# A change to a kernel

A Trainium2 kernel in raw Bass. Each change is traced through the code before it is run; then its result is given, and at the end why.

## The inputs

The reference program's inputs, by name, type and shape:

~~~text
x: float32 [64, 32, 128]
ctx_1024: float32 [64, 257, 128]
L0_xattn_wq: float32 [128, 1024]
L0_xattn_wk: float32 [128, 1024]
L0_xattn_wv: float32 [128, 1024]
L0_xattn_wo: float32 [1024, 128]
L0_xattn_bo: float32 [128]
L0_xattn_w1: float32 [128, 512]
L0_xattn_b1: float32 [512]
L0_xattn_w2: float32 [512, 128]
L0_xattn_b2: float32 [128]
L0_xattn_ln1_g: float32 [128]
L0_xattn_ln1_b: float32 [128]
L0_xattn_ln2_g: float32 [128]
L0_xattn_ln2_b: float32 [128]
L0_attn_Wq: float32 [8, 16, 128, 64]
L0_attn_bq: float32 [8, 16, 64]
L0_attn_Wk: float32 [8, 16, 128, 64]
L0_attn_bk: float32 [8, 16, 64]
L0_attn_Wv: float32 [8, 16, 128, 64]
L0_attn_bv: float32 [8, 16, 64]
L0_attn_Wo: float32 [8, 1024, 128]
L0_attn_bo: float32 [8, 128]
L0_attn_ln1_s: float32 [8, 128]
L0_attn_ln1_b: float32 [8, 128]
L0_attn_W1: float32 [8, 128, 512]
L0_attn_b1: float32 [8, 512]
L0_attn_W2: float32 [8, 512, 128]
L0_attn_b2: float32 [8, 128]
L0_attn_ln2_s: float32 [8, 128]
L0_attn_ln2_b: float32 [8, 128]
L0_ffn_w_gate: float32 [512, 128]
L0_ffn_w_up: float32 [512, 128]
L0_ffn_w_down: float32 [128, 512]
L1_xattn_Wq: float32 [128, 128]
L1_xattn_Wk: float32 [128, 128]
L1_xattn_Wv: float32 [128, 128]
L1_xattn_Wp: float32 [128, 128]
L1_xattn_focusing_factor: float32 []
L1_attn_Wq: float32 [128, 128]
L1_attn_Wk: float32 [128, 128]
L1_attn_Wv: float32 [128, 128]
L1_ffn_router_w: float32 [128, 8]
L1_ffn_gate_proj: float32 [8, 128, 352]
L1_ffn_up_proj: float32 [8, 128, 352]
L1_ffn_down_proj: float32 [8, 352, 128]
~~~

## The kernel

This version passes the check below. Parts that the changes do not touch are left out, as marked.

~~~python
from contextlib import ExitStack, contextmanager
import numpy as np
import concourse.bass as bass
from concourse import mybir
P = 128
B, S, D = 64, 32, 128
TOK = B * S
HALF = TOK // 2
BANK = 512
F32 = mybir.dt.float32
BF16 = mybir.dt.bfloat16
F32R = mybir.dt.float32r
ACT = mybir.ActivationFunctionType
ALU = mybir.AluOpType
AX_X = mybir.AxisListType.X
# ... lines 16 to 35 left out
def wait_past(eng, sem, value):
    if isinstance(value, int) and value <= 0:
        return
    eng.wait_ge(sem, value)
# ... lines 40 to 43 left out
class Chain:
    def __init__(self, eng, sem, base=0):
        self.eng, self.sem, self.base, self.n = eng, sem, base, 0
    def done(self, ins):
        ins.then_inc(self.sem, 1)
        self.n += 1
        self.eng.wait_ge(self.sem, self.base + self.n)
def bcast(ap, n):
    return ap.unsqueeze(2).broadcast_to([ap.shape[0], ap.shape[1], n])
def by_batch(ap):
    return ap.rearrange("p (b s) -> p b s", s=S)
def layernorm_all(nc, sems, ones, eps, src, dst, psum, tmp, loads=None):
    mean_ready, centred, squared, var_ready, rstd_ready, chain, done = sems
    parts = TOK // BANK
# ... lines 58 to 104 left out
def l0_attention(nc, x_in, consts, layers_dram):
    with ExitStack() as ctx:
        def sb(name, shape, dt=F32):
            return ctx.enter_context(nc.sbuf_tensor("a_" + name, shape, dt))
        sem = ctx.enter_context(semaphores(nc, "a_"))
        ones, eps5, eps6 = consts["mean"], consts["eps5"], consts["eps6"]
        tile_q, tile_k, tile_v, tile_t = (ctx.enter_context(nc.psum_tensor(f"a_ps{i}", [P, HALF], F32))
# ... lines 112 to 134 left out
        q_ready, k_ready, v_ready = sem("q_ready"), sem("k_ready"), sem("v_ready")
# ... lines 136 to 165 left out
        with nc.Block() as block:
# ... lines 167 to 174 left out
                def project(n, par, half, u, part):
                    tile, free, ready = ((tile_q, q_parts, q_ready), (tile_k, k_feat, k_ready),
                                         (tile_v, kv_prod, v_ready))[part]
                    wait_past(pe, free, n)
                    for j in range(2):
                        t0 = half * HALF + j * BANK
                        last = nc.tensor.matmul(bank(tile, j), col(par, part * HK + u * P, P),
                                                x[:, t0:t0 + BANK], start=True, stop=True)
                    last.then_inc(ready, 1)
# ... lines 184 to 333 left out
            def _(act):
# ... lines 335 to 366 left out
                def gelu_hidden(v, par):
                    wait_ahead(act, w2_done, v)
                    for c, tile in enumerate(UP_TILES):
                        act.wait_ge(hid_ready, 4 * v + c + 1)
                        nc.scalar.activation(hid[:, c, :], tile[:, :], ACT.Gelu_apprx_tanh,
                                             bias=bias(par, C_BF1 + c)).then_inc(hid_gelu, 1)
# ... lines 373 to 421 left out
                def tail_alone(v, par):
# ... lines 423 to 431 left out
                    def gelu_out_part(j):
                        wait_ahead(act, wo_done, v + 1 + j)
                        nc.scalar.activation(bank(g, j), bank(tile_t, j), ACT.Gelu_apprx_tanh,
                                             bias=bias(par, C_BO)).then_inc(gelu_done, 1)
                    def gelu_hidden_part(j):
                        for c in range(FCH):
                            act.wait_ge(hid_ready, 4 * v + 4 * j + c + 1)
                            nc.scalar.activation(bank(hid[:, c, :], j), bank(LAST_UP_TILES[c], j), ACT.Gelu_apprx_tanh,
                                                 bias=bias(par, C_BF1 + c)).then_inc(hid_gelu, 1)
                    def gelu_down_part(j):
                        wait_ahead(act, normed, 2 * v + 1 + j)
                        wait_ahead(act, w2_done, v + 1 + j)
                        nc.scalar.activation(bank(g, j), bank(tile_t, j), ACT.Gelu_apprx_tanh,
                                             bias=bias(par, C_BF2)).then_inc(gelu_done, 1)
# ... lines 446 to 468 left out
            def _(dve):
# ... lines 470 to 604 left out
                def tail_alone(v, par):
                    parts = [slice(j * BANK, (j + 1) * BANK) for j in range(2)]
# ... lines 607 to 643 left out
TILES = TOK // P
ROUND = 1.5 * 2.0 ** 23
def l0_ffn(nc, x_in, consts, dram):
    with ExitStack() as ctx:
        def sb(name, shape, dt=F32):
            return ctx.enter_context(nc.sbuf_tensor("f_" + name, shape, dt))
        sem = ctx.enter_context(semaphores(nc, "f_"))
        ones, ident, eps5 = consts["mean"], consts["ident"], consts["eps5"]
        banks = [ctx.enter_context(nc.psum_tensor(f"f_ps{i}", [P, HALF], F32)) for i in range(4)]
        xn = sb("xn", [P, TOK])
# ... lines 654 to 659 left out
        wt = sb("wt", [P, 3, FF], BF16)
# ... lines 661 to 669 left out
        scale = sb("scale", [P, TILES])
        back = sb("back", [P, TILES])
# ... lines 672 to 679 left out
        chain, wsum_done, wsum_read = sem("chain"), sem("wsum_done"), sem("wsum_read")
# ... lines 681 to 683 left out
        with nc.Block() as block:
            @block.tensor
            def _(pe):
# ... lines 687 to 692 left out
                turned = banks[3][:, :].bitcast(BF16).rearrange("p (t c) -> p t c", c=P)
# ... lines 694 to 697 left out
            def _(act):
                act.wait_ge(xq_turned, 1)
                turned = banks[3][:, :].bitcast(BF16).rearrange("p (t c) -> p t c", c=P)
# ... lines 701 to 738 left out
        with nc.Block() as block:
            @block.tensor
            def _(pe):
# ... lines 742 to 748 left out
                with pe.Fori(0, TILES // 2) as i:
                    for b in range(2):
                        pe.wait_ge(h_quant, 2 * i + (b + 1))
                        turned = banks[2][:, b * FF:(b + 1) * FF].bitcast(BF16)
# ... lines 753 to 767 left out
            def _(act):
                with act.Fori(0, TILES // 2) as i:
                    for b in range(2):
# ... lines 771 to 773 left out
                        nc.scalar.activation(gate[:, b, :], banks[b][:, 0:FF], ACT.Silu,
                                             scale=gback[:, bass.ds(t, 1)]).then_inc(gated, 1)
# ... lines 776 to 822 left out
def pack_ffn(a):
    down = a["L0_ffn_w_down"].T.reshape(FCH, P, D).transpose(1, 0, 2).reshape(P, 1, FF)
    return {"ffnw": np.ascontiguousarray(np.concatenate(
        [a["L0_ffn_w_gate"].T.reshape(P, 1, FF), a["L0_ffn_w_up"].T.reshape(P, 1, FF), down], axis=1))}
EXPERTS = 8
# ... lines 828 to 839 left out
def l1_moe(nc, x_in, consts, dram):
    with ExitStack() as ctx:
        def sb(name, shape, dt=F32):
            return ctx.enter_context(nc.sbuf_tensor("m_" + name, shape, dt))
        sem = ctx.enter_context(semaphores(nc, "m_"))
        ones, ident, eps5 = consts["mean"], consts["ident"], consts["eps5"]
        tile_g, tile_u, tile_o, tile_w = banks = [ctx.enter_context(nc.psum_tensor(f"m_ps{i}", [P, HALF], F32))
                                                  for i in range(4)]
        xn = sb("xn", [P, TOK])
# ... lines 849 to 861 left out
        beats = sb("beats", [P, TILES, EXPERTS])
        red = sb("red", [P, TILES])
        wt = sb("wt", [EXPERTS, TOK])
# ... lines 865 to 872 left out
        scores, chain, shifted, exped = (sem(n) for n in ("scores", "chain", "shifted", "exped"))
# ... lines 874 to 932 left out
        with nc.Block() as block:
# ... lines 934 to 941 left out
            def _(pe):
# ... lines 943 to 947 left out
                def spread(k, par, half):
# ... lines 949 to 976 left out
                def down(k, par, half):
# ... lines 978 to 1039 left out
            def _(dve):
# ... lines 1041 to 1059 left out
                def down(k, par, half):
# ... lines 1061 to 1071 left out
def pack_moe(a):
    down = np.zeros((EXPERTS, 3 * P, D), np.float32)
    down[:, :EF] = a["L1_ffn_down_proj"]
    down = down.reshape(EXPERTS, 3, P, D).transpose(0, 2, 1, 3).reshape(EXPERTS, P, 3 * D)
# ... lines 1076 to 1088 left out
def l1_attention(nc, x_in, consts, dram):
    with ExitStack() as ctx:
        def sb(name, shape, dt=F32):
            return ctx.enter_context(nc.sbuf_tensor("t_" + name, shape, dt))
        sem = ctx.enter_context(semaphores(nc, "t_"))
        ones, eps5 = consts["mean"], consts["eps5"]
        xn = sb("xn", [P, TOK])
# ... lines 1096 to 1099 left out
        with ExitStack() as inner:
            def sbi(name, shape, dt=F32):
                return inner.enter_context(nc.sbuf_tensor("t_" + name, shape, dt))
# ... lines 1103 to 1111 left out
            with ExitStack() as pctx:
                banks = [pctx.enter_context(nc.psum_tensor(f"t_ps{i}", [P, HALF], F32)) for i in range(4)]
# ... lines 1114 to 1116 left out
                projected, kept, stored, spread, cleared = (sem(n) for n in ("projected", "kept", "stored", "spread", "cleared"))
# ... lines 1118 to 1154 left out
            with ExitStack() as pctx:
# ... lines 1156 to 1167 left out
                def rows_of(ap):
                    return ap[:, :].rearrange("p (n j t) -> p n j t", j=HEADS, t=2)
# ... lines 1170 to 1173 left out
                with nc.Block() as block:
# ... lines 1175 to 1204 left out
                    def _(act):
                        def exponentials(i):
                            act.wait_ge(shifted, i + 1)
                            nc.scalar.activation(prob[:, :], prob[:, :], ACT.Exp).then_inc(exped, 1)
# ... lines 1209 to 1254 left out
        with ExitStack() as pctx:
            banks = [pctx.enter_context(nc.psum_tensor(f"t_pn{i}", [P, HALF], F32)) for i in range(4)]
            mu = sb("mu", [P, B])
            y_ready, y_mean, y_centred, y_squared, y_var = (sem(n) for n in ("y_ready", "y_mean", "y_centred", "y_squared", "y_var"))
            chain, var_sum, rstd_done, out_done = (sem(n) for n in ("chain", "var_sum", "rstd_done", "out_done"))
# ... lines 1260 to 1327 left out
LGROUPS = 4
KCH = 4
U_SLOTS = ((0, 1), (0, 2))
Y_SLOTS = ((0, 1), (2, 0), (1, 2))
def q_phase(nc, sem, x_in, consts, dram, w, w_loaded, vec, q_res, qn, wvo, wk_hi, wk_lo):
    with ExitStack() as inner:
        def sbi(name, shape, dt=F32):
            return inner.enter_context(nc.sbuf_tensor("x_" + name, shape, dt))
        ones, ident, eps5, back8 = consts["mean"], consts["ident"], consts["eps5"], consts["ln256"]
        banks = [inner.enter_context(nc.psum_tensor(f"x_pa{i}", [P, HALF], F32)) for i in range(4)]
# ... lines 1338 to 1343 left out
        qs = sbi("qs", [P, 2, HALF])
# ... lines 1345 to 1352 left out
        vl = sbi("vl", [P, 2 * LGROUPS, D])
# ... lines 1354 to 1360 left out
        for k, (src, dst) in enumerate(((x_in, q_res), (q_res, xq))):
# ... lines 1362 to 1372 left out
        with nc.Block() as block:
# ... lines 1374 to 1521 left out
            def _(dve):
# ... lines 1523 to 1529 left out
                def scale(t):
# ... lines 1531 to 1572 left out
                for g in range(LGROUPS):
                    wait_past(dve, zl_ready, g - 1)
                    for half in range(2):
                        dve.wait_ge(own_ready, 2 * g + (half + 1))
                        nc.vector.tensor_tensor(s_own[:, g % 2, half, :].rearrange("p (b s) -> p b s", s=S),
                                                own_ps[g % 2][:, half * BANK:(half + 1) * BANK].rearrange("p (b s) -> p b s", s=S),
                                                bcast(w[:, X_MASK:X_MASK + 16], S), ALU.mult).then_inc(own_done, 1)
# ... lines 1580 to 1582 left out
def context_loop(nc, sem, consts, dram, w, vec, q_res, qn, wvo, wk_hi, wk_lo):
    with ExitStack() as inner:
        def sbi(name, shape, dt=F32):
            return inner.enter_context(nc.sbuf_tensor("x_" + name, shape, dt))
        def bank_of(name):
            return inner.enter_context(nc.psum_tensor("x_b_" + name, [P, BANK], F32))
# ... lines 1589 to 1627 left out
        with nc.Block() as block:
# ... lines 1629 to 1636 left out
            def _(pool):
                gb = w[:, X_G:X_G + D].unsqueeze(1).broadcast_to([P, CT, D])
                bb = w[:, X_B:X_B + D].unsqueeze(1).broadcast_to([P, CT, D])
                for j in range(pairs):
                    pool.wait_ge(x_done, j + 1)
                    for e in range(2):
                        b = 2 * j + e
                        wait_past(pool, y_ready, b - 5)
# ... lines 1645 to 1648 left out
            def _(pe):
                def turn(b):
# ... lines 1651 to 1654 left out
                    last.then_inc(turned, 1)
                def keys(b, c):
# ... lines 1657 to 1662 left out
                    last.then_inc(k_ready, 1)
# ... lines 1664 to 1670 left out
                def outputs(b, i):
# ... lines 1672 to 1674 left out
                    if i == CT - 1:
                        ins.then_inc(y_ready, 1)
# ... lines 1677 to 1725 left out
            def _(act):
                nc.scalar.preload_act_table_set(LOG_EXP)
                def inverse_std(j):
                    act.wait_ge(mv_done, j + 1)
                    nc.scalar.activation(rstd[:, :], mv[:, :, 1], ACT.Ln, bias=eps5).then_inc(rv_log, 1)
                    act.wait_ge(rv_log, j + 1)
                    nc.scalar.activation(rstd[:, :], rstd[:, :], ACT.Exp, scale=-0.5).then_inc(r_done, 1)
                def turn(b):
                    act.wait_ge(turned, b + 1)
                    wait_past(act, a_ready, CT * (b - 3))
                    nc.scalar.activation(kt_hi[:, b % 4, :], b_turn[:, 0:CT * P], ACT.Copy).then_inc(kt_high, 1)
                def square(b, c):
                    n = KCH * b + c
                    act.wait_ge(k_ready, n + 1)
                    wait_past(act, n_summed, n - 1)
                    nc.scalar.activation(sqk[:, n % 2, :], b_k[n % 2][:, :], ACT.Square).then_inc(k_squared, 1)
                def inverse_norm(b):
                    act.wait_ge(n_kept, b + 1)
                    nc.scalar.activation(rn[:, b % 4, :], rn[:, b % 4, :], ACT.Ln, scale=NORM_SCALE).then_inc(n_log, 1)
                    act.wait_ge(n_log, b + 1)
                    nc.scalar.activation(rn[:, b % 4, :], rn[:, b % 4, :], ACT.Exp, scale=-0.5, bias=back8).then_inc(rn_done, 1)
                def high(n):
                    G, r = n // 4, n % 4
                    wait_past(act, a_ready, CT * (GB * (G - 1) + 4))
                    for par in range(2):
                        act.wait_ge(u_ready, 2 * n + 2)
                        nc.scalar.activation(u_hi[:, u_quarters(G), 4 * r + par:4 * r + 4:2, :].rearrange("p q h t -> p h q t"),
                                             b_u[par][:, :].rearrange("p (h q t) -> p h q t", h=2, q=2), ACT.Copy).then_inc(u_high, 1)
                def keep(b):
                    act.wait_ge(y_ready, b + 1)
                    wait_past(act, z_ready, b // GB - 1 + b % GB // 4)
                    nc.scalar.activation(yg[:, y_slot(b), :, q_tok(b)], b_y[:, :].rearrange("p (h s) -> p h s", s=S),
                                         ACT.Copy).then_inc(y_kept, 1)
# ... lines 1759 to 1784 left out
            def _(dve):
# ... lines 1786 to 1805 left out
                def norm(b, c):
                    n = KCH * b + c
                    dve.wait_ge(k_squared, n + 1)
                    nc.vector.tensor_reduce(rn[:, b % 4, 8 * c:8 * c + 8], sqk[:, n % 2, :].rearrange("p (h d) -> p h d", d=XDH),
                                            AX_X, ALU.add).then_inc(n_summed, 1)
# ... lines 1811 to 1813 left out
                def weigh(b, i):
                    dve.wait_ge(rn_done, b + 1)
                    wait_past(dve, y_ready, b)
                    dve.wait_ge(a_ready, CT * b + i + 1)
                    nc.vector.tensor_tensor(sc[:, i, :].rearrange("p (h s) -> p h s", s=S), b_a[i][:, :].rearrange("p (h s) -> p h s", s=S),
                                            bcast(rn[:, b % 4, XH * i:XH * (i + 1)], S), ALU.mult).then_inc(sc_done, 1)
# ... lines 1820 to 1826 left out
                def add_z(G):
                    dve.wait_ge(z_ready, G + 1)
                    first, second = Y_SLOTS[G % 3]
# ... lines 1830 to 1865 left out
def l0_xattn(nc, x_in, consts, dram):
    with ExitStack() as ctx:
        def sb(name, shape, dt=F32):
            return ctx.enter_context(nc.sbuf_tensor("x_" + name, shape, dt))
        sem = ctx.enter_context(semaphores(nc, "x_"))
        ones, ident, eps5, back8 = consts["mean"], consts["ident"], consts["eps5"], consts["ln256"]
# ... lines 1872 to 1876 left out
        with ExitStack() as attn:
            def sba(name, shape, dt=F32):
                return attn.enter_context(nc.sbuf_tensor("x_" + name, shape, dt))
# ... lines 1880 to 1884 left out
        with ExitStack() as inner:
# ... lines 1886 to 1893 left out
            with ExitStack() as norm:
                banks = [norm.enter_context(nc.psum_tensor(f"x_pm{i}", [P, HALF], F32)) for i in range(4)]
                layernorm_all(nc, ln_sems, ones, eps5, q_res, xm, banks, tmp, loads=load_mlp)
# ... lines 1897 to 1900 left out
            parts = TOK // BANK
            def of(t):
                return slice(t * BANK, (t + 1) * BANK)
            with nc.Block() as block:
                @block.tensor
                def _(pe):
                    def up(t, c):
# ... lines 1908 to 1912 left out
                    def down(t, c):
# ... lines 1914 to 1920 left out
                    for t in range(parts + 1):
                        for c in range(4):
                            if t < parts:
                                up(t, c)
                            if t:
                                down(t - 1, c)
                @block.scalar
                def _(act):
                    for n in range(4 * parts):
                        act.wait_ge(h_ready, n + 1)
                        wait_past(act, o_ready, n // 4 - 1)
                        nc.scalar.activation(hid[:, n // 4 % 2, n % 4, :], h_ps[n % 4][:, :], ACT.Gelu, bias=vec(1 + n % 4)).then_inc(h_gelu, 1)
                @block.vector
                def _(dve):
                    for t in range(parts):
                        nc.vector.tensor_scalar(xm[:, of(t)], xm[:, of(t)], vec(8), vec(9), ALU.mult, ALU.add).then_inc(xm_ready, 1)
                    nc.vector.tensor_tensor(x_in[:, :], x_in[:, :], q_res[:, :], ALU.add).then_inc(x_added, 1)
                    dve.wait_ge(x_added, 1)
                    for t in range(parts):
                        dve.wait_ge(o_ready, t + 1)
                        nc.vector.scalar_tensor_tensor(out=x_in[:, of(t)], in0=o_ps[t % 2][:, :], scalar=vec(5), in1=x_in[:, of(t)],
                                                       op0=ALU.add, op1=ALU.add).then_inc(o_added, 1)
def pack_xattn0(a):
    n = lambda k: a["L0_xattn_" + k]
    rows = lambda m: m.reshape(-1, P, D).transpose(1, 0, 2).reshape(P, -1)
    along = lambda v: np.broadcast_to(v.reshape(1, D), (P, D))
    col = lambda v: v.reshape(-1, P).T
    own = np.tile(np.eye(16, dtype=np.float32), (P // 16, 1))
    packed = np.concatenate([n("wq"), rows(n("wv").T), rows(n("wo")), n("wk"), rows(n("wk").T),
                             along(n("ln1_g")), along(n("ln1_b")), col(n("bo")), col(n("b1")),
                             col(n("b2")), col(n("ln1_g")), col(n("ln1_b")), col(n("ln2_g")), col(n("ln2_b")),
                             own, n("w1"), rows(n("w2"))], axis=1)
    assert packed.shape[1] == X_FIRST + XCOLS
    return {"xattn_w": np.ascontiguousarray(packed), "ctx": a["ctx_1024"]}
XH1 = 16
XDH1 = D // XH1
KEEP = 5
CTX_UNITS = B // 4
UT = 8
FIRST = 3
KV = D + 1
Y_WQ, Y_WK, Y_WV, Y_WP, Y_M32, Y_M257, Y_F, Y_LAST = 0, 128, 256, 384, 512, 640, 768, 769
YCOLS = Y_LAST + B
def l1_xattn(nc, x_in, consts, dram):
    with ExitStack() as ctx:
        def sb(name, shape, dt=F32):
            return ctx.enter_context(nc.sbuf_tensor("y_" + name, shape, dt))
        sem = ctx.enter_context(semaphores(nc, "y_"))
        ones, ident, eps5, eps6 = consts["mean"], consts["ident"], consts["eps5"], consts["eps6"]
        k_tile0, k_tile1, v_tile, kv = banks = [ctx.enter_context(nc.psum_tensor(f"y_ps{i}", [P, HALF], F32)) for i in range(4)]
        k_tile = (k_tile0, k_tile1)
        xn = sb("xn", [P, TOK])
        qt = sb("qt", [P, TOK])
        w = sb("w", [P, YCOLS])
        cx = sb("cx", [P, 2, UT * P])
# ... lines 1976 to 2003 stand in the diff
            sp.dma_start(w[:, :], dram["xattn1_w"]).then_inc(w_loaded, 16)
            for par in range(2):
                sp.dma_start(cx[:, par, :], dram["ctx_t"][par]).then_inc(c_loaded[par], 16)
        ln_sems = [sem(n) for n in ("ln_mean", "ln_centred", "ln_squared", "ln_var", "ln_rstd", "ln_chain", "ln_normed")]
        layernorm_all(nc, ln_sems, ones, eps5, x_in, xn, banks, ex[:, :, :].rearrange("p a b -> p (a b)"), first_loads)
        factor = w[:, Y_F:Y_F + 1]
        LAST = FIRST + CTX_UNITS - 1
        def rows_of(n):
            return B if isinstance(n, int) and n == 2 else P
        def tiles_of(n):
            return 1 if isinstance(n, int) and n == 2 else UT
        def all_steps(eng, step):
            for n in range(FIRST + 1):
                step(n, n % 2, 0)
            with eng.Fori(0, (CTX_UNITS - 4) // 2) as i:
                for par in range(2):
                    step(2 * i + (FIRST + 1 + par), (FIRST + 1 + par) % 2, i)
            for n in range(LAST - 2, LAST + 1):
                step(n, n % 2, 0)
        with nc.Block() as block:
            @block.sync
            def _(sp):
                with sp.Fori(0, (CTX_UNITS - 2) // 2) as i:
                    for par in range(2):
                        sp.wait_ge(v_ready, 2 * i + (par + 2))
                        sp.dma_start(cx[:, par, :], dram["ctx_t"][bass.ds(2 * i + (par + 2), 1)].rearrange("a p c -> (a p) c")
# ... lines 2030 to 2084 stand in the diff
                        pe.wait_ge(scaled, n + 1)
                        wait_past(pe, qt_done, n)
                        for t in range(UT):
                            last = nc.tensor.transpose(kv[:, t * P:(t + 1) * P], ex[:, b, t * P:(t + 1) * P], ident)
                        last.then_inc(turned, 1)
                    if not fixed or n >= FIRST:
                        if fixed and n == FIRST:
                            pe.wait_ge(qt_done, 2)
                            pe.wait_ge(spread, 1)
                        sums(n, b)
                all_steps(pe, step)
                outputs(LAST)
                pe.wait_ge(y_done, CTX_UNITS)
                for h in range(2):
                    for j in range(2):
                        t0 = h * HALF + j * BANK
                        last = nc.tensor.matmul(k_tile[h][:, j * BANK:(j + 1) * BANK], w[:, Y_WP:Y_WP + P], xn[:, t0:t0 + BANK],
                                                start=True, stop=True)
                    last.then_inc(o_ready, 1)
            @block.scalar
            def _(act):
                nc.scalar.preload_act_table_set(LOG_EXP)
                def negative(m, b):
                    r, c = rows_of(m), tiles_of(m) * P
                    act.wait_ge(k_ready, m + 1)
# ... lines 2110 to 2123 stand in the diff
                    nc.scalar.activation(lg[0:r, b, 0:c * P], ab[0:r, b, 0:c * P], ACT.Ln).then_inc(log_done, 1)
                    act.wait_ge(log_done, m + 1)
                    nc.scalar.activation(lg[0:r, b, 0:c * P], lg[0:r, b, 0:c * P], ACT.Copy, scale=factor[0:r]).then_inc(zf_done, 1)
                def exponentials(m, b):
                    r = rows_of(m)
                    act.wait_ge(nm_done, m + 1)
                    if not isinstance(m, int) or m > FIRST + 1:
                        act.wait_ge(kv_ready, m - (FIRST + 1))
                    elif m >= 2:
                        act.wait_ge(turned, min(m - 1, 2))
                    dst = el[:, :] if r == B else ex[:, b, :]
                    for t in range(tiles_of(m)):
                        last = nc.scalar.activation(dst[:, t * P:(t + 1) * P], lg[0:r, b, t * P:(t + 1) * P], ACT.Exp,
                                                    bias=nm[0:r, b, t:t + 1], accum_out=esum[0:r, b, t:t + 1])
                    last.then_inc(exp_done, 1)
                act.wait_ge(w_loaded, 16)
                negative(0, 0)
                negative(1, 1)
                logs(0, 0)
                exponentials(0, 0)
                def step(n, b, i):
# ... lines 2145 to 2164 stand in the diff
            def _(dve):
                def absolute(m, b):
                    r, c = rows_of(m), tiles_of(m)
                    dve.wait_ge(neg_done, m + 1)
                    wait_past(dve, log_done, m - 1)
                    nc.vector.scalar_tensor_tensor(out=ab[0:r, b, 0:c * P], in0=k_tile[b][0:r, 0:c * P], scalar=1e-6,
                                                   in1=lg[0:r, b, 0:c * P], op0=ALU.add, op1=ALU.max).then_inc(abs_done, 1)
                    dve.wait_ge(abs_done, m + 1)
                    tiles = ab[0:r, b, 0:c * P].rearrange("p (t d) -> p t d", d=P)
                    nc.vector.tensor_reduce(total[0:r, b, 0:c], tiles, AX_X, ALU.add).then_inc(red_done, 1)
# ... lines 2175 to 2262 stand in the diff
                mask_sums(LAST)
                divide(LAST)
                for h in range(2):
                    t = slice(h * HALF, (h + 1) * HALF)
# ... lines 2267 to 2274 stand in the diff
    assert packed.shape[1] == YCOLS
    units = ctx[:, :CTX - 1].transpose(0, 2, 1).reshape(CTX_UNITS, 4, D, CTX - 1).transpose(0, 2, 1, 3).reshape(CTX_UNITS, D, -1)
    return {"xattn1_w": np.ascontiguousarray(packed), "ctx_t": np.ascontiguousarray(units)}
CONST_COLS = 384
def host_consts():
    c = np.zeros((P, CONST_COLS), np.float32)
    c[:, 0:128] = 1.0 / D
    c[:, 128:256] = np.eye(P, dtype=np.float32)
    c[:, 256] = 1e-5
    c[:, 257] = 1e-6
    c[:, 258] = 8.0 * np.log(2.0)
    return c
def consts_of(c):
    return {"mean": c[:, 0:128], "ident": c[:, 128:256], "eps5": c[:, 256:257], "eps6": c[:, 257:258],
            "ln256": c[:, 258:259]}
def pack_layers(a):
    qkv = [a["L0_attn_" + n].transpose(0, 2, 1, 3).reshape(LAYERS, D, HK) for n in ("Wq", "Wk", "Wv")]
    wo = a["L0_attn_Wo"].reshape(LAYERS, CH, P, D).transpose(0, 2, 1, 3).reshape(LAYERS, P, CH * D)
    w2 = a["L0_attn_W2"].reshape(LAYERS, FCH, P, D).transpose(0, 2, 1, 3).reshape(LAYERS, P, FCH * D)
    bq = [a["L0_attn_" + n].reshape(LAYERS, CH, P).transpose(0, 2, 1) for n in ("bq", "bk", "bv")]
    v = lambda n: a["L0_attn_" + n].reshape(LAYERS, P, 1)
    b1 = a["L0_attn_b1"].reshape(LAYERS, FCH, P).transpose(0, 2, 1)
    return np.ascontiguousarray(np.concatenate(
        qkv + [wo, a["L0_attn_W1"], w2] + bq + [v("bo"), v("ln1_s"), v("ln1_b"), b1, v("b2"), v("ln2_s"), v("ln2_b")], axis=2))
def perceiver(nc, x_in, const_dram, out, xattn0, layers, ffn, xattn1, attn1, moe):
    with ExitStack() as ctx:
        x = ctx.enter_context(nc.sbuf_tensor("x_all", [P, TOK], F32))
        c = ctx.enter_context(nc.sbuf_tensor("consts", [P, CONST_COLS], F32))
        x_loaded, x_stored = (ctx.enter_context(nc.semaphore(n)) for n in ("x_loaded", "x_stored"))
        with nc.Block() as block:
            @block.sync
            def _(sp):
                sp.dma_start(x[:, :], x_in).then_inc(x_loaded, 16)
                sp.dma_start(c[:, :], const_dram).then_inc(x_loaded, 16)
# ... lines 2309 to 2321 left out
def kernel(**inputs):
    import concourse.bacc as bacc
    from concourse.bass_utils import run_bass_kernel_spmd
    a = {k: np.asarray(v) for k, v in inputs.items()}
    nc = bacc.Bacc("TRN2", target_bir_lowering=False, num_devices=1)
    arrays = {}
    def dram(name, array):
        arrays[name] = np.ascontiguousarray(array)
        return nc.dram_tensor(name, arrays[name].shape, mybir.dt.from_np(arrays[name].dtype), kind="ExternalInput").ap()
# ... lines 2331 to 2340 left out
~~~

## The check

Each version is built for the chip and then run in the instruction-level simulator with its race detector on. The run must end, and the outputs must be finite and agree with the reference within bounds. A version can fail by a data race, a semaphore race, a deadlock, NaN or inf, wrong values, a read of memory that it has not written, or a refusal by the build. The simulator fills memory that was never written with NaN and refuses most reads of bytes that still belong to an earlier tile.

## Change 1, to the kernel above

~~~diff
--- before.py
+++ after.py
@@ -1976,28 +1976,27 @@
         lg = sb("lg", [P, 2, UT * P])
         ab = sb("ab", [P, 2, UT * P])
         ex = sb("ex", [P, 2, UT * P])
-        beats = sb("beats", [P, 3, UT * XH1, XDH1], BF16)
-        ahead = sb("ahead", [P, UT * XH1, XDH1], BF16)
-        behind = sb("behind", [P, UT * XH1, XDH1], BF16)
-        later = sb("later", [P, 1, XDH1], BF16)
+        beats = sb("beats", [P, 3, UT, P], BF16)
+        ahead = sb("ahead", [P, UT, P], BF16)
+        behind = sb("behind", [P, UT, P], BF16)
+        later = sb("later", [P, 1, P], BF16)
         total = sb("total", [P, 2, UT])
-        zmax = sb("zmax", [P, UT])
         nm = sb("nm", [P, 2, UT])
         esum = sb("esum", [P, 2, UT])
-        scale = sb("scale", [P, UT])
+        scale = sb("scale", [P, 2, UT])
         vs = sb("vs", [P, 2, UT, KV])
         el = sb("el", [B, P])
         vl = sb("vl", [B, KV])
         vlm = sb("vlm", [B, B, KV])
         kvm = sb("kvm", [P, 4, P])
-        zm = sb("zm", [P, 4, P])
+        qk = sb("qk", [P, 4, S])
         zr = sb("zr", [P, 4 * S])
         names = ("w_loaded", "c_loaded0", "c_loaded1", "k_ready", "v_ready", "neg_done", "abs_done", "red_done", "log_done",
-                 "zf_done", "nm_done", "exp_done", "v_kept", "zmax_done", "chain", "s_chain", "z_chain", "sel_done", "scaled", "turned", "qt_done",
+                 "zf_done", "nm_done", "exp_done", "v_kept", "chain", "s_chain", "z_log", "z_inv", "sel_done", "scale_set", "scaled", "turned", "qt_done",
                  "kv_ready", "kvm_done", "y_ready", "y_done", "spread", "ranks_set", "o_ready", "o_added")
         s = {n: sem(n) for n in names}
         (w_loaded, c_loaded0, c_loaded1, k_ready, v_ready, neg_done, abs_done, red_done, log_done, zf_done, nm_done, exp_done,
-         v_kept, zmax_done, chain, s_chain, z_chain, sel_done, scaled, turned, qt_done, kv_ready, kvm_done, y_ready, y_done, spread, ranks_set,
+         v_kept, chain, s_chain, z_log, z_inv, sel_done, scale_set, scaled, turned, qt_done, kv_ready, kvm_done, y_ready, y_done, spread, ranks_set,
          o_ready, o_added) = (s[n] for n in names)
         c_loaded = (c_loaded0, c_loaded1)
         def first_loads(sp):
@@ -2030,55 +2029,64 @@
                                      ).then_inc(c_loaded[par], 16)
             @block.tensor
             def _(pe):
-                def project(m, b, i):
+                def tokens_of(m, t, b):
+                    if isinstance(m, int) and m < 2:
+                        t0 = (m * UT + t) * P
+                        return xn[:, t0:t0 + P]
+                    if isinstance(m, int) and m == 2:
+                        return w[:, Y_LAST:Y_LAST + B]
+                    return cx[:, 1 - b, t * P:(t + 1) * P]
+                def project_k(m, b, i):
                     wait_past(pe, abs_done, m - 1)
-                    if isinstance(m, int) and m < 2:
-                        for t in range(UT):
-                            t0 = (m * UT + t) * P
-                            last = nc.tensor.matmul(k_tile[b][:, t * P:(t + 1) * P], xn[:, t0:t0 + P], w[:, Y_WQ:Y_WQ + P],
-                                                    start=True, stop=True)
-                        last.then_inc(k_ready, 1)
-                        return
-                    left = isinstance(m, int) and m == 2
-                    if not left:
-                        j0 = (1 - b)
+                    if not isinstance(m, int) or m > 2:
+                        j0 = 1 - b
                         if isinstance(m, int):
                             pe.wait_ge(c_loaded[j0], 16 * ((m - FIRST) // 2 + 1))
                         else:
                             pe.wait_ge(c_loaded[j0], 16 * i + (32 if j0 else 48))
+                    c0 = Y_WQ if isinstance(m, int) and m < 2 else Y_WK
+                    for t in range(tiles_of(m)):
+                        last = nc.tensor.matmul(k_tile[b][0:rows_of(m), t * P:(t + 1) * P], tokens_of(m, t, b), w[:, c0:c0 + P],
+                                                start=True, stop=True)
+                    last.then_inc(k_ready, 1)
+                def project_v(m, b):
                     wait_past(pe, v_kept, m - 2)
-                    for tile, c0, ready in ((k_tile[b], Y_WK, k_ready), (v_tile, Y_WV, v_ready)):
-                        for t in range(tiles_of(m)):
-                            tokens = w[:, Y_LAST:Y_LAST + B] if left else cx[:, 1 - b, t * P:(t + 1) * P]
-                            last = nc.tensor.matmul(tile[0:rows_of(m), t * P:(t + 1) * P], tokens, w[:, c0:c0 + P],
-                                                    start=True, stop=True)
-                        last.then_inc(ready, 1)
+                    for t in range(tiles_of(m)):
+                        last = nc.tensor.matmul(v_tile[0:rows_of(m), t * P:(t + 1) * P], tokens_of(m, t, b), w[:, Y_WV:Y_WV + P],
+                                                start=True, stop=True)
+                    last.then_inc(v_ready, 1)
                 def sums(n, b):
-                    pe.wait_ge(scaled, n + 1)
+                    pe.wait_ge(scale_set, n + 1)
+                    pe.wait_ge(v_kept, n - 1)
                     pe.wait_ge(sel_done, n + 1)
                     wait_past(pe, y_done, n - FIRST)
+                    for h in range(2):
+                        nc.tensor.matmul(kv[:, h * BANK:h * BANK + 2 * KV], el[:, :],
+                                         vlm[:, bass.ds(n * 4 + (2 * h - 4 * FIRST), 2), :].rearrange("p q c -> p (q c)"),
+                                         start=True, stop=False)
                     for q in range(4):
                         out = kv[:, q // 2 * BANK + q % 2 * KV:q // 2 * BANK + (q % 2 + 1) * KV]
                         for t in range(2):
-                            nc.tensor.matmul(out, ex[:, b, (2 * q + t) * P:(2 * q + t + 1) * P], vs[:, b, 2 * q + t, :],
-                                             start=(t == 0), stop=False)
-                        last = nc.tensor.matmul(out, el[:, :], vlm[:, n * 4 + (q - 4 * FIRST), :], start=False, stop=True)
+                            last = nc.tensor.matmul(out, ex[:, b, (2 * q + t) * P:(2 * q + t + 1) * P], vs[:, b, 2 * q + t, :],
+                                                    start=False, stop=(t == 1 and q % 2 == 1))
                     last.then_inc(kv_ready, 1)
                 def outputs(n):
                     pe.wait_ge(kvm_done, n - (FIRST - 1))
+                    wait_past(pe, y_done, n - FIRST)
                     for q in range(4):
                         qs = qt[:, bass.ds(n * (4 * S) + (q * S - FIRST * 4 * S), S)]
                         nc.tensor.matmul(kv[:, 384 + q * S:384 + (q + 1) * S], kvm[:, q, :], qs, start=True, stop=True)
-                        last = nc.tensor.matmul(kv[:, BANK + 384 + q * S:BANK + 384 + (q + 1) * S], zm[:, q, :], qs,
-                                                start=True, stop=True)
-                    last.then_inc(y_ready, 1)
+                    nc.tensor.matmul(kv[:, BANK + 384:BANK + 512], w[:, Y_M257:Y_M257 + P], qk[:, :, :].rearrange("p q s -> p (q s)"),
+                                     start=True, stop=True).then_inc(y_ready, 1)
                 pe.wait_ge(w_loaded, 16)
-                project(0, 0, 0)
-                project(1, 1, 0)
+                project_k(0, 0, 0)
+                project_k(1, 1, 0)
                 def step(n, b, i):
                     fixed = isinstance(n, int)
                     if not fixed or n + 2 <= LAST:
-                        project(n + 2, b, i)
+                        project_k(n + 2, b, i)
+                    if not fixed or 2 <= n + 1 <= LAST:
+                        project_v(n + 1, 1 - b)
                     if not fixed or n > FIRST:
                         outputs(n - 1)
                     if fixed and n < 2:
@@ -2110,14 +2118,21 @@
                     wait_past(act, exp_done, m - 1)
                     nc.scalar.activation(lg[0:r, b, 0:c], k_tile[b][0:r, 0:c], ACT.Identity, scale=-0.01, bias=eps6[0:r]).then_inc(neg_done, 1)
                 def keep_values(m, b):
-                    if isinstance(m, int) and m < 2:
-                        return
                     act.wait_ge(v_ready, m - 1)
+                    act.wait_ge(scale_set, m + 1)
                     if isinstance(m, int) and m == 2:
-                        nc.scalar.activation(vl[:, 0:D], v_tile[0:B, 0:D], ACT.Copy).then_inc(v_kept, 1)
+                        nc.scalar.activation(vl[:, 0:D], v_tile[0:B, 0:D], ACT.Copy, scale=scale[0:B, b, 0:1]).then_inc(v_kept, 1)
                         return
                     wait_past(act, kv_ready, m - (FIRST + 1))
-                    nc.scalar.activation(vs[:, b, :, 0:D], v_tile[:, :].rearrange("p (t d) -> p t d", d=D), ACT.Copy).then_inc(v_kept, 1)
+                    for t in range(UT):
+                        last = nc.scalar.activation(vs[:, b, t, 0:D], v_tile[:, t * P:(t + 1) * P], ACT.Copy, scale=scale[:, b, t:t + 1])
+                    last.then_inc(v_kept, 1)
+                def invert_z(n):
+                    act.wait_ge(y_ready, n - (FIRST - 1))
+                    wait_past(act, y_done, n - FIRST)
+                    nc.scalar.activation(zr[:, :], kv[:, BANK + 384:BANK + 512], ACT.Ln, bias=eps6).then_inc(z_log, 1)
+                    act.wait_ge(z_log, n - (FIRST - 1))
+                    nc.scalar.activation(zr[:, :], zr[:, :], ACT.Exp, scale=-1.0).then_inc(z_inv, 1)
                 def logs(m, b):
                     r, c = rows_of(m), tiles_of(m)
                     act.wait_ge(abs_done, m + 1)
@@ -2145,20 +2160,24 @@
                     fixed = isinstance(n, int)
                     if not fixed or n < LAST:
                         logs(n + 1, 1 - b)
+                    if not fixed or n >= 2:
+                        keep_values(n, b)
+                    if not fixed or n < LAST:
+                        exponentials(n + 1, 1 - b)
                     if not fixed or n + 2 <= LAST:
                         negative(n + 2, b)
-                    if not fixed or n < LAST:
-                        exponentials(n + 1, 1 - b)
+                    if not fixed or n > FIRST:
+                        invert_z(n - 1)
                     if fixed and n < 2:
                         act.wait_ge(turned, n + 1)
                         nc.scalar.activation(qt[:, n * HALF:(n + 1) * HALF], kv[:, :], ACT.Copy).then_inc(qt_done, 1)
-                    if not fixed or n + 2 <= LAST:
-                        keep_values(n + 2, b)
                 all_steps(act, step)
+                invert_z(LAST)
             LINKS = 3 * (XDH1 - 1)
             @block.gpsimd
             def _(pool):
-                pool.wait_ge(scaled, 3)
+                pool.wait_ge(scale_set, 3)
+                pool.wait_ge(v_kept, 1)
                 nc.gpsimd.tensor_tensor(vlm[:, :, :], vl[:, :].unsqueeze(1).broadcast_to([B, B, KV]),
                                         bcast(ident[0:B, 0:B], KV), ALU.mult).then_inc(spread, 1)
             @block.vector
@@ -2175,88 +2194,93 @@
                 def minus_max(m, b):
                     r, c = rows_of(m), tiles_of(m)
                     dve.wait_ge(zf_done, m + 1)
-                    nc.vector.tensor_reduce(zmax[0:r, 0:c], lg[0:r, b, 0:c * P].rearrange("p (t d) -> p t d", d=P), AX_X,
-                                            ALU.max).then_inc(zmax_done, 1)
-                    dve.wait_ge(zmax_done, m + 1)
                     wait_past(dve, exp_done, m - 1)
-                    nc.vector.tensor_scalar(nm[0:r, b, 0:c], zmax[0:r, 0:c], -1.0, None, ALU.mult).then_inc(nm_done, 1)
+                    nc.vector.tensor_reduce(nm[0:r, b, 0:c], lg[0:r, b, 0:c * P].rearrange("p (t d) -> p t d", d=P), AX_X,
+                                            ALU.max, negate=True).then_inc(nm_done, 1)
                 def scales(n, b):
                     r, c = rows_of(n), tiles_of(n)
+                    dve.wait_ge(exp_done, n + 1)
+                    wait_past(dve, v_kept, n - 3)
                     k = Chain(dve, s_chain, 2 * n)
-                    k.done(nc.vector.reciprocal(scale[0:r, 0:c], esum[0:r, b, 0:c]))
-                    k.done(nc.vector.scalar_tensor_tensor(out=scale[0:r, 0:c], in0=total[0:r, b, 0:c], scalar=1.0 / D,
-                                                          in1=scale[0:r, 0:c], op0=ALU.mult, op1=ALU.mult))
-                def choose(n, b):
-                    r, g = rows_of(n), tiles_of(n) * XH1
-                    dve.wait_ge(exp_done, n + 1)
-                    v = (ex[:, b, :] if r == P else el[:, :]).rearrange("p (g i) -> p g i", i=XDH1)
-                    up, down = ahead[0:r, 0:g, :], behind[0:r, 0:g, :]
-                    width, count = XDH1, [LINKS * n]
+                    of = scale[0:r, b, 0:c]
+                    k.done(nc.vector.reciprocal(of, esum[0:r, b, 0:c]))
+                    k.done(nc.vector.scalar_tensor_tensor(out=of, in0=total[0:r, b, 0:c], scalar=1.0 / D,
+                                                          in1=of, op0=ALU.mult, op1=ALU.mult))
+                    if isinstance(n, int) and n < 2:
+                        return
+                    if isinstance(n, int) and n == 2:
+                        nc.vector.tensor_copy(vl[:, D:KV], scale[0:B, b, 0:1]).then_inc(scale_set, 3)
+                        return
+                    wait_past(dve, kv_ready, n - (FIRST + 1))
+                    nc.vector.tensor_copy(vs[:, b, :, D:KV], scale[:, b, :].unsqueeze(2)).then_inc(scale_set, 1)
+                def choose(n, b, between):
+                    r, c = rows_of(n), tiles_of(n)
+                    v = (ex[:, b, :] if r == P else el[:, :]).rearrange("p (t d) -> p t d", d=P)
+                    up, down = ahead[0:r, 0:c, :], behind[0:r, 0:c, :]
+                    count = [LINKS * n]
+                    def first(d):
+                        return slice(0, P - d * XH1)
+                    def from_(d):
+                        return slice(d * XH1, P)
                     def step(ins, back):
                         ins.then_inc(chain, 1)
                         count[0] = count[0] + 1
                         dve.wait_ge(chain, count[0] - back)
                     def compare(d, out, back):
-                        step(nc.vector.tensor_tensor(out, v[:, :, 0:width - d], v[:, :, d:width], ALU.is_ge), back)
-                    won = [beats[0:r, k, 0:g, :] for k in range(3)]
-                    compare(1, down[:, :, 0:width - 1], 0)
-                    compare(2, won[2][:, :, 0:width - 2], 1)
-                    step(nc.vector.tensor_tensor(up[:, :, 1:width], down[:, :, 0:width - 1],
-                                                 later[0:r, :, 1:width].broadcast_to([r, g, width - 1]), ALU.add), 1)
-                    for d in range(2, width):
+                        step(nc.vector.tensor_tensor(out, v[:, :, first(d)], v[:, :, from_(d)], ALU.is_ge), back)
+                    won = [beats[0:r, k, 0:c, :] for k in range(3)]
+                    compare(1, down[:, :, first(1)], 0)
+                    compare(2, won[2][:, :, first(2)], 1)
+                    step(nc.vector.tensor_tensor(up[:, :, from_(1)], down[:, :, first(1)],
+                                                 later[0:r, :, from_(1)].broadcast_to([r, c, P - XH1]), ALU.add), 1)
+                    for d in range(2, XDH1):
                         k = d % 3
-                        if d + 1 < width:
-                            compare(d + 1, won[(d + 1) % 3][:, :, 0:width - d - 1], 1)
-                        step(nc.vector.tensor_tensor(down[:, :, 0:width - d], down[:, :, 0:width - d], won[k][:, :, 0:width - d], ALU.add), 1)
-                        step(nc.vector.tensor_tensor(up[:, :, d:width], up[:, :, d:width], won[k][:, :, 0:width - d], ALU.add),
-                             1 if d + 1 < width else 0)
+                        if d + 1 < XDH1:
+                            compare(d + 1, won[(d + 1) % 3][:, :, first(d + 1)], 1)
+                        step(nc.vector.tensor_tensor(down[:, :, first(d)], down[:, :, first(d)], won[k][:, :, first(d)], ALU.add), 1)
+                        step(nc.vector.tensor_tensor(up[:, :, from_(d)], up[:, :, from_(d)], won[k][:, :, first(d)], ALU.add),
+                             1 if d + 1 < XDH1 else 0)
+                        if d == 3:
+                            between()
                     step(nc.vector.tensor_tensor(won[0], up, down, ALU.subtract), 0)
                     nc.vector.scalar_tensor_tensor(out=v, in0=won[0], scalar=float(KEEP), in1=v, op0=ALU.is_lt, op1=ALU.mult).then_inc(sel_done, 1)
                 def mask_sums(n):
                     dve.wait_ge(kv_ready, n - (FIRST - 1))
+                    wait_past(dve, y_ready, n - FIRST)
                     parts = kv[:, :].rearrange("p (h c) -> p h c", h=2)[:, :, 0:2 * KV].rearrange("p h (e c) -> p h e c", c=KV)
-                    for dst, src, c0 in ((kvm, parts[:, :, :, 0:D], Y_M32), (zm, parts[:, :, :, D:KV].broadcast_to([P, 2, 2, D]), Y_M257)):
-                        mask = w[:, c0:c0 + D].unsqueeze(1).unsqueeze(1).broadcast_to([P, 2, 2, D])
-                        last = nc.vector.tensor_tensor(dst[:, :, :].rearrange("p (h e) c -> p h e c", e=2), src, mask, ALU.mult)
-                    last.then_inc(kvm_done, 1)
+                    mask = w[:, Y_M32:Y_M32 + D].unsqueeze(1).unsqueeze(1).broadcast_to([P, 2, 2, D])
+                    nc.vector.tensor_tensor(kvm[:, :, :].rearrange("p (h e) c -> p h e c", e=2), parts[:, :, :, 0:D], mask, ALU.mult)
+                    qs = qt[:, bass.ds(n * (4 * S) - FIRST * 4 * S, 4 * S)].rearrange("p (h e s) -> p h e s", h=2, e=2)
+                    nc.vector.tensor_tensor(qk[:, :, :].rearrange("p (h e) s -> p h e s", e=2), parts[:, :, :, D:KV].broadcast_to([P, 2, 2, S]),
+                                            qs, ALU.mult).then_inc(kvm_done, 1)
                 def divide(n):
-                    dve.wait_ge(y_ready, n - (FIRST - 1))
-                    k = Chain(dve, z_chain, 2 * n - 2 * FIRST)
-                    k.done(nc.vector.tensor_scalar(zr[:, :], kv[:, BANK + 384:BANK + 512], 1e-6, None, ALU.add))
-                    k.done(nc.vector.reciprocal(zr[:, :], zr[:, :]))
+                    dve.wait_ge(z_inv, n - (FIRST - 1))
                     nc.vector.tensor_tensor(xn[:, bass.ds(n * (4 * S) - FIRST * 4 * S, 4 * S)], kv[:, 384:512], zr[:, :],
                                             ALU.mult).then_inc(y_done, 1)
                 dve.wait_ge(w_loaded, 16)
                 absolute(0, 0)
                 minus_max(0, 0)
                 for buffer, i in ((ahead, 0), (behind, XDH1 - 1)):
-                    nc.vector.memset(buffer[:, :, i:i + 1], float(XDH1 - 1 - i))
+                    nc.vector.memset(buffer[:, :, i * XH1:(i + 1) * XH1], float(XDH1 - 1 - i))
                 for i in range(XDH1):
-                    last = nc.vector.memset(later[:, :, i:i + 1], float(XDH1 - 1 - i))
+                    last = nc.vector.memset(later[:, :, i * XH1:(i + 1) * XH1], float(XDH1 - 1 - i))
                 last.then_inc(ranks_set, 1)
                 dve.wait_ge(ranks_set, 1)
                 def step(n, b, i):
                     fixed = isinstance(n, int)
+                    def between():
+                        if not fixed or n > FIRST:
+                            mask_sums(n - 1)
+                        if not fixed or n < LAST:
+                            minus_max(n + 1, 1 - b)
                     if not fixed or n < LAST:
                         absolute(n + 1, 1 - b)
-                    choose(n, b)
-                    if not fixed or n > FIRST:
-                        mask_sums(n - 1)
-                    if not fixed or n < LAST:
-                        minus_max(n + 1, 1 - b)
                     scales(n, b)
+                    choose(n, b, between)
                     if fixed and n < 2:
                         dve.wait_ge(sel_done, n + 1)
                         nc.vector.tensor_tensor(ex[:, b, :].rearrange("p (t d) -> p t d", d=P), ex[:, b, :].rearrange("p (t d) -> p t d", d=P),
-                                                bcast(scale[:, :], P), ALU.mult).then_inc(scaled, 1)
-                    elif fixed and n == 2:
-                        dve.wait_ge(v_kept, 1)
-                        nc.vector.tensor_copy(vl[:, D:KV], scale[0:B, 0:1])
-                        nc.vector.tensor_scalar(vl[:, 0:D], vl[:, 0:D], scale[0:B, 0:1], None, ALU.mult).then_inc(scaled, 1)
-                    else:
-                        dve.wait_ge(v_kept, n - 1)
-                        nc.vector.tensor_copy(vs[:, b, :, D:KV], scale[:, :].unsqueeze(2))
-                        nc.vector.tensor_tensor(vs[:, b, :, 0:D], vs[:, b, :, 0:D], bcast(scale[:, :], D), ALU.mult).then_inc(scaled, 1)
+                                                bcast(scale[:, b, :], P), ALU.mult).then_inc(scaled, 1)
                     if not fixed or n > FIRST:
                         divide(n - 1)
                 all_steps(dve, step)
@@ -2267,8 +2291,10 @@
                     dve.wait_ge(o_ready, h + 1)
                     nc.vector.tensor_tensor(x_in[:, t], x_in[:, t], k_tile[h][:, :], ALU.add).then_inc(o_added, 1)
 def pack_xattn1(a):
+    by_place = np.arange(D).reshape(XH1, XDH1).T.reshape(-1)
     wt = [a["L1_xattn_" + n].T for n in ("Wq", "Wk", "Wv", "Wp")]
-    same_head = np.kron(np.eye(XH1, dtype=np.float32), np.ones((XDH1, XDH1), np.float32))
+    wt[0:2] = [m[:, by_place] for m in wt[0:2]]
+    same_head = np.kron(np.eye(XH1, dtype=np.float32), np.ones((XDH1, XDH1), np.float32))[by_place]
     factor = np.broadcast_to(a["L1_xattn_focusing_factor"].reshape(1, 1), (P, 1))
     ctx = a["ctx_1024"]
     packed = np.concatenate(wt + [same_head / S, same_head / CTX, factor, ctx[:, CTX - 1].T], axis=1).astype(np.float32)
~~~

### Trace

1. Hunks in order.
- Buffers: `beats`, `ahead`, `behind` and `later` are reshaped. `scale` gains a parity axis. `zm` and `zmax` go, `qk` [P,4,32] comes. New semaphores are `z_log`, `z_inv`, `scale_set`.
- TensorE: `project` splits into `project_k` and `project_v`. `sums` opens each `kv` bank with one `el`×`vlm` matmul. `outputs` makes the normaliser from `qk`.
- ScalarE: `keep_values` applies `scale`. `invert_z` is new (`kv` bank 1, `zr`).
- ScalarE `step` is reordered; GpSimd waits on `scale_set` and `v_kept`.
- VectorE: `negate=True`; `scales` moves before `choose`; place-major slices; `between()`; `qk`; a shorter `divide`.
- Host: `by_place` permutes the Wq/Wk columns and the mask rows.

2. Counts. FIRST=3, LAST=18; fixed steps are 0..3 and 16..18, the loop covers 4..15.
- After unit m: `k_ready`=m+1, `v_ready`=m−1, `v_kept`=m−1.
- `scale_set`=m+1: 3 at m=2 in one increment, then +1 each.
- `kv_ready`, `kvm_done`, `y_ready`, `z_log`, `z_inv`, `y_done` each equal m−2, ending at 16, which matches `pe.wait_ge(y_done, CTX_UNITS)`.
- `scaled` now stops at 2, and its remaining wait sits under `n < 2`, asking for 1 and 2.
- `chain` per step: 3 + 5 compares + 12 adds + 1 = 21 = `LINKS`.

3. Can start-up deadlock?
- Step 0: `minus_max(1)` inside `between` needs `zf_done` 2. `logs(1)` needs `abs_done` 2, issued earlier in that VectorE step. `negative(2)` needs `k_ready` 3, and `project_k(2)` needs only `abs_done` 1.
- Step 1: `project_v(2)` has wait value 0 and runs at once.
- Step 2: `keep_values(2)` needs `v_ready` 1 and `scale_set` 3. `scales(2)` needs `exp_done` 3, issued in ScalarE step 1. `project_v(3)` then finds `v_kept` 1.
- Step 3: `spread` follows `scale_set` 3 and `v_kept` 1, both already met.

4. A middle trip, n=8.
- VectorE `absolute(9)` needs `neg_done` 10, from ScalarE step 7. `scales(8)` needs `exp_done` 9, `v_kept` 5 and `kv_ready` 4, all from earlier steps.
- ScalarE `logs(9)`, then `keep_values(8)`: `v_ready` 7 (PE step 7) and `scale_set` 9.
- PE `project_k(10)` needs `abs_done` 9 and a load released by `v_ready` 7. `project_v(9)` needs `v_kept` 7.
- `mask_sums(7)` needs `kv_ready` 5 and `y_ready` 4. `outputs(7)` follows it.
- `exponentials(9)` needs `nm_done` 10 from `between`. `negative(10)` needs `k_ready` 11. `invert_z(7)` needs `y_ready` 5.
- `divide(7)` follows, then `sums(8)` on `y_done` 5. Every wait points backwards, so no cycle forms.
- After step 18: `mask_sums(18)`, `outputs(18)`, `invert_z(18)`, `divide(18)` chain at value 16.

5. `cx` reload. Unit 3 has b=1, and `project_v(n + 1, 1 - b)` in step 2 passes 1, so both projections read `cx[:, 0]`. The reload waits `v_ready` 2, raised by `project_v(3)`, the last reader. `project_v` has no `c_loaded` wait of its own, but `project_k` of the same unit waited one PE step earlier.

6. PSUM banks of `kv`. The Trainium skill, "PSUM — Partial Sum Buffer", says two engines in one bank and quadrant collide even on different columns or as two readers. Is the new ScalarE reader ordered?
- `invert_z(n)` reads bank 1 after `y_ready`, which follows `kvm_done`, so `mask_sums(n)` is finished.
- `divide(n)` reads bank 0 after `z_inv`; the dropped `y_ready` wait is carried through ScalarE.
- `sums(n+1)` waits `y_done` n−2, after both readers. `mask_sums(n+1)` follows through `kv_ready`.
- `v_tile`: `project_v(m)` waits `v_kept` m−2, which is `keep_values(m−1)`.

7. Accumulation in `sums`. That page also says a start matmul clears the bits of its whole bank and sets those of the columns it writes. The opening matmuls write columns 0:258 and 512:770 with `start=True`, on 128 partitions, each inside one bank. The eight later matmuls have `start=False` and land on 0:129, 129:258, 512:641 and 641:770, where bits are set, so they add. `outputs` writes 384:512 and 896:1024 only after `mask_sums` has read. `vlm` index `n*4 + 2h − 12` runs from 0 to 62, plus 2, within 64.

8. SBUF hazards.
- `scale[b]`: last ScalarE reader is `keep_values(n−2)`, closed by `wait_past(dve, v_kept, n - 3)`. ScalarE reads after `scale_set`, whose copy follows the `s_chain` wait.
- `vs[b]`: both writers wait `kv_ready` n−4, which is `sums(n−2)`. `sums(n)` waits on `scale_set` and `v_kept`.
- `vl`: column D by VectorE, 0:D by ScalarE; GpSimd waits on both.
- `kvm`, `qk`: written in `mask_sums`, guarded by `wait_past(dve, y_ready, n - FIRST)`. Only the second instruction increments; that page calls the VectorE queue strict FIFO, and both writes precede the increment there.
- `qt` read on VectorE: `kv_ready` 1 follows PE's `qt_done` 2.
- `zr`: Ln after `y_done` n−3, Exp after `z_log`.
- `nm`: `exp_done` m−1 is kept. `choose` lost its `exp_done` wait, and `scales` holds it just before.
- `esum[b]`: the next write waits `nm_done`, raised after `scales(n)`.

9. Values. `by_place[i*16+h] = h*8+i`, so place i fills columns 16i:16i+16. `first(d)` against `from_(d)` compares place i with i+d in the same head. The memsets fill `ahead` 0:16 with 7 and `behind` 112:128 with 0, exactly the columns the first compare and add leave unwritten. Mask rows follow the permuted features, while columns stay in value order. The normaliser Σp M257[p,c]·ksum[p]·q[p,s] equals the old `zm` form. Features are exponentials times a positive scale or masked zeros, so Ln sees at least 1e-6 and exp(−ln) is finite.

10. Operand legality. `qk` takes one PSUM and one SBUF input. Copy with a pointer scale matches the printed `scale=factor[0:r]`. On `negate=True` the Trainium skill does not say. "Trainium Kernel Development and Optimization" in the Trainium skill gives 1 as the increment for compute semaphores, so `then_inc(scale_set, 3)` stays open: no printed line shows a refusal. SBUF use shrinks.

11. Weighing. No wait cycle, unguarded access or value error was found. The open points are the increment of 3 and `negate=True`, both possible build refusals resting on builder behaviour that is not printed. The riskiest new access is the ScalarE read of `kv` bank 1 in `invert_z`, closed by `act.wait_ge(y_ready, n - (FIRST - 1))` before it and `wait_past(pe, y_done, n - FIRST)` after it. The version is expected to pass.

Verdict before the run: it passes the check (chance of passing: 77 in 100).

### Result

The version passed the check. It also gave the right result on a Trainium2 chip.

## Why change 1 passed

A near version failed with a data race:

~~~text
PsumBankConflict: PSUM bank conflict (core 0): PE WRITE(y_ps3) and the earlier DVE READ(y_ps3) both use PSUM bank 6, partitions 0-31, and nothing orders them: the earlier instruction is DVE instruction #2420 and engine PE is only synchronized with DVE instructions through #2419.
Prior Instruction I-14027 : DVE TensorTensor out=[dt.float32@y_xn_set:R[DVE_tmp_14028][[2048, 128], [1, 128]]] in=[dt.float32@y_ps3_set+384:[[1024, 128], [1, 128]], dt.float32@y_zr_set:[[128, 128], [1, 128]]] op=AluOpType.mult  update:S[y_y_done]++1
[cut]
~~~

From that version to this one:

~~~diff
--- before.py
+++ after.py
@@ -2060,5 +2060,5 @@
                     pe.wait_ge(v_kept, n - 1)
                     pe.wait_ge(sel_done, n + 1)
-                    wait_past(pe, kvm_done, n - FIRST)
+                    wait_past(pe, y_done, n - FIRST)
                     for h in range(2):
                         nc.tensor.matmul(kv[:, h * BANK:h * BANK + 2 * KV], el[:, :],
~~~

The weak place is `kv`, which the message calls `y_ps3`. `sums(n)` opens it with the new `el`×`vlm` matmuls into columns 0:258 and 512:770, while `divide(n - 1)` reads `kv[:, 384:512]`. Columns 0:258 and 384:512 are disjoint but lie in one 512-column bank. The rule comes from the Trainium skill, "PSUM — Partial Sum Buffer": two engines in one bank and quadrant collide even on different columns. The message agrees.

The line that holds is `wait_past(pe, y_done, n - FIRST)` in `sums`, which the earlier kernel also had. For n=4 it asks for `y_done` 1, raised by `divide(3)` itself.

The near version waited on `kvm_done` n−3, raised earlier by `mask_sums(n - 1)`. Its message names the reader: I-14027 reads `y_ps3` at +384 with `y_zr`, writes `y_xn` and raises `y_y_done`, which is `divide`. PE was synchronised through #2419, one short of #2420; #2419 is likely the `sel_done` instruction that ends `choose`, just before `divide`. The writer is cut from the message and is likely the first opening matmul. The `y_done` wait in `outputs(n)` comes after `sums(n)`, too late to help.

Since `divide` waits on `z_inv`, the same line also keeps `invert_z` apart from the write to columns 512:770 (not run).

The trace in hindsight. Step 6 decided it: "`sums(n+1)` waits `y_done` n−2, after both readers" is the line the near version lacked. 

Step 11 named the right closing line but ranked `invert_z` as the riskiest reader; the near run stopped on `divide` in bank 6.

Step 10's doubts are settled: the build took `negate=True` and `then_inc(scale_set, 3)`, and the chip gave the right result, although the skill page gives 1 for compute semaphores.

Step 8 closed `kvm` on VectorE's FIFO queue, and the runs showed no fault there.

To carry over. When matmuls that write a PSUM tile are added or moved, check that the first of them is ordered, directly or through another engine's waits, after the last reader of that bank on each other engine, including readers of other columns. A semaphore from an earlier reader on the same engine does not cover a later one.
